# A change to a kernel

A Trainium2 kernel in raw Bass. Each change is traced through the code before it is run; then its result is given, and at the end why.

## The inputs

The reference program's inputs, by name, type and shape:

~~~text
x: float32 [64, 64, 1024]
cond_512: float32 [64, 128]
L0_cond_weights: float32 [4, 64, 64, 3]
L0_cond_biases: float32 [4, 64]
L0_cond_mod_w: float32 [4, 64, 128]
L0_cond_mod_b: float32 [4, 64]
L1_cond_weights: float32 [4, 64, 64, 3]
L1_cond_biases: float32 [4, 64]
L1_cond_mod_w: float32 [4, 64, 128]
L1_cond_mod_b: float32 [4, 64]
L2_cond_weights: float32 [4, 64, 64, 3]
L2_cond_biases: float32 [4, 64]
L2_cond_mod_w: float32 [4, 64, 128]
L2_cond_mod_b: float32 [4, 64]
L3_cond_weights: float32 [4, 64, 64, 3]
L3_cond_biases: float32 [4, 64]
L3_cond_mod_w: float32 [4, 64, 128]
L3_cond_mod_b: float32 [4, 64]
~~~

## The kernel

This version passes the check below. Parts that the changes do not touch are left out, as marked.

~~~python
from contextlib import ExitStack
import numpy as np
import concourse.bass as bass
from concourse import mybir
F32 = mybir.dt.float32
F32R = mybir.dt.float32r
ALU = mybir.AluOpType
ACT = mybir.ActivationFunctionType
IDENT = ACT.Identity
NB, C, L, SD = 64, 64, 1024, 128
NBLK, NLAY, K = 4, 4, 3
NL = NBLK * NLAY
SCALE = 1.0 / float(np.sqrt(C * K ** 2))
EPS = 1e-8
M = L // 2
XW = M + 1
ZPAD = 2
GS = 8
NG = NB // GS
NR = 3
QS = 4
STEPS = [(2 * (p // (2 * NBLK)) + p % 2, (p // 2) % NBLK) for p in range(NG * NBLK)]
NS = len(STEPS)
NN = NS * GS
NQ = NN // QS
V_LEAD, G_LEAD = 6, 4
EDGE_SLOTS = (3, 4, 6, 7)
SETUP_SLOTS = (0, 1, 2, 5)
NJ = 7
ALLBLUR = [1, 6, 15, 20, 15, 6, 1]
ZP, OP, VG, EP = 0, 2, 4, 6
# ... lines 32 to 40 left out
def build(nc, x, style, weights, biases, mod_w, mod_b, ident_d, coef_d, out):
    ctx = ExitStack()
    with ctx:
        def sb(name, shape, dt=F32):
            return ctx.enter_context(nc.sbuf_tensor(name, shape, dt))
        def sem(name):
            return ctx.enter_context(nc.semaphore(name))
        ps = ctx.enter_context(nc.psum_tensor("ps", [128, 8, 512], F32))
        wT = sb("wT", [128, NL, K, C])
        w1nat = sb("w1nat", [C, NBLK, C * K])
        w0f = sb("w0f", [128, NBLK, 4, C])
        w3f = sb("w3f", [128, NBLK, 2, C])
        w2l = sb("w2l", [128, NBLK, 4, C])
        rh = sb("rh", [128, NBLK, NJ, C], F32R)
        rl = sb("rl", [128, NBLK, NJ, C], F32R)
# ... lines 56 to 59 left out
        X = sb("X", [128, NR * GS, XW])
        raw = [sb(f"raw{i}", [128, 2 * XW]) for i in range(2)]
        ot = [sb(f"ot{i}", [128, L]) for i in range(2)]
# ... lines 63 to 85 left out
        en = sb("en", [128, 2, GS, 2])
        def xcols(lo, n):
            return X[:, 2 * GS:3 * GS, :].rearrange("p s m -> p (s m)")[:, lo:lo + n]
        LC = NLAY * C
        wnat = xcols(0, NL * C * K)[0:C].rearrange("p (l w) -> p l w", l=NL)
        wsq = xcols(0, LC * K)[C:128].rearrange("p (l t c) -> p l t c", l=NLAY, t=K)
        wsum = wsq[:, :, 0, :]
        ssq = xcols(LC * K, LC)[C:128].rearrange("p (l b) -> p l b", l=NLAY)
        sall, dall, var, tmp = (xcols(NL * C * K + i * LC, LC).rearrange("p (l b) -> p l b", l=NLAY) for i in range(4))
        mwn = ot[0][:, :].rearrange("p (l d) -> p l d", l=NL // 2)
        mwT = ot[0][:, :].rearrange("p (l c) -> p l c", l=NL)
        rf = [ot[1][:, i * NJ * C:(i + 1) * NJ * C].rearrange("p (j c) -> p j c", j=NJ) for i in range(2)]
        ident = ot[1][:, 2 * NJ * C:2 * NJ * C + 128]
        style_n = ot[1][0:NB, 0:SD]
        vecn = ot[1][0:2 * NL, SD:SD + 128]
        misc = sb("misc", [128, 2 * NB + 2 * NL + NJ * K])
        styleT = misc[:, 0:NB]
        beta = misc[:, NB:2 * NB]
        vec = misc[:, 2 * NB:2 * NB + 2 * NL]
        coef = misc[:, 2 * NB + 2 * NL:2 * NB + 2 * NL + NJ * K]
        bv = xcols(LC * K + LC, 2 * NB)[C:128].rearrange("p (i b) -> p i b", i=2)
        s = {n: sem(f"s_{n}") for n in [
            "c_small",
            "tr0", "vec",
            "tr", "wT", "Sp", "sq", "Dp", "var", "rcp", "sqrt", "bp1", "bv1", "bv2", "bp2", "tabs",
            "rt", "wl", "dve_set", "z0",
            "xcopy", "xhi", "xlo", "conv0", "zhi", "zlo", "convg", "xnew",
            "w3q", "w0q", "w0h", "w0l", "V", "vf", "vh", "vl", "G", "gp", "gh", "gl",
# ... lines 114 to 116 left out
        s_raw = [sem(f"s_raw{i}") for i in range(2)]
        s_out = [sem(f"s_out{i}") for i in range(2)]
        def where(n):
            st, i = divmod(n, GS)
            g, k = STEPS[st]
            return st, k, g * GS + i, (g % NR) * GS + i
        def nth(b, k):
            g, i = divmod(b, GS)
            return STEPS.index((g, k)) * GS + i
        def loads_at(n):
            st, i = divmod(n, GS)
            if st + 2 < NS and STEPS[st + 2][1] == 0 and STEPS[st + 2][0] >= 2:
                return STEPS[st + 2][0] * GS + i
            return None
        def v_at(n):
            q, i = divmod(n + V_LEAD, QS)
            return q if i == 0 and 0 <= q < NQ else None
        def g_at(n):
            q, i = divmod(n + G_LEAD, QS)
            return q if i == 0 and 0 <= q < NQ else None
        def edge_at(n):
            st, i = divmod(n, GS)
            if -4 <= n < 0:
                return 0, n + 4
            return (st + 1, EDGE_SLOTS.index(i)) if n >= 0 and i in EDGE_SLOTS and st + 1 < NS else (None, None)
        def setup_at(n):
            st, i = divmod(n, GS)
            if n >= 0 and st % 2 == 0 and i in SETUP_SLOTS and st // 2 + 1 < NBLK:
                return st // 2 + 1, SETUP_SLOTS.index(i)
            if n >= 0 and st % 2 == 1 and i == 0 and st // 2 + 1 < NBLK:
                return st // 2 + 1, 4
            return None, None
        FIRST = -V_LEAD
        block = ctx.enter_context(nc.Block())
        @block.sync
        def _(sp):
            def load(b):
                r = raw[b % 2]
                if b >= 2:
                    sp.wait_ge(s["xcopy"], b - 1)
                else:
                    sp.wait_ge(s["z0"], 1)
                sp.dma_start(r[0:C, 1:L + 1], x[b]).then_inc(s_raw[b % 2], 16)
                sp.dma_start(r[C:128, 0:L], x[b]).then_inc(s_raw[b % 2], 16)
            def store(j):
                n = nth(2 * j + 1, NBLK - 1)
                sp.wait_ge(s["xnew"], n + 1)
                sp.wait_ge(s["oed"], 2 * j + 2)
                sp.dma_start(out[2 * j:2 * j + 2].rearrange("b c t -> (b c) t"), ot[j % 2][:, :]) \
                    .then_inc(s_out[j % 2], 16)
            sp.dma_start(ident, ident_d).then_inc(s["c_small"], 16)
            sp.dma_start(coef, coef_d).then_inc(s["c_small"], 16)
            sp.dma_start(style_n, style).then_inc(s["c_small"], 16)
            for k in range(NBLK):
                for h in range(2):
                    sp.dma_start(vecn[4 * k:4 * k + 4, h * C:(h + 1) * C], mod_b[k]).then_inc(s["c_small"], 16)
                    sp.dma_start(vecn[NL + 4 * k:NL + 4 * k + 4, h * C:(h + 1) * C], biases[k]).then_inc(s["c_small"], 16)
            for b in range(2 * GS):
                load(b)
            for n in range(NN + 1):
                if n < NN and loads_at(n) is not None:
                    load(loads_at(n))
                if n >= 1 and n % 2 == 0 and where(n - 1)[1] == NBLK - 1:
                    store(where(n - 1)[2] // 2)
            for i in range(2):
                sp.wait_ge(s_out[i], 16 * (NB // 4))
        @block.tensor
        def _(pe):
            fl = ps[:, EP:EP + 2, :].rearrange("p k n -> p (k n)")
            def setup(k, stage):
                if stage == 0:
                    pe.wait_ge(s_w[k], 48)
                    if k >= 1:
                        pe.wait_ge(s["ov"], 2 * k - 1)
                    for j in range(2):
                        pe.transpose(fl[:, j * 128:j * 128 + 128], mwn[:, 2 * k + j, :], ident)
                    for l in range(NLAY):
                        w = wnat[:, 4 * k + l, :].rearrange("p (i t) -> p i t", t=K)
                        for t in range(K):
                            a = 4 * C + (l * K + t) * C
                            for h in range(2):
                                m = pe.matmul(fl[h * C:(h + 1) * C, a:a + C], w[:, :, t], ident[0:C, 0:C],
                                              start=True, stop=True, skip_group_check=True)
                    m.then_inc(s["tr"], 1)
                elif stage == 1:
                    pe.wait_ge(s["wT"], k + 1)
                    for l in range(NLAY):
                        for h in range(2):
                            m = pe.matmul(fl[h * C:(h + 1) * C, l * NB:(l + 1) * NB], mwT[:, 4 * k + l, :], styleT,
                                          start=True, stop=True, skip_group_check=True)
                    m.then_inc(s["Sp"], 1)
                elif stage == 2:
                    pe.wait_ge(s["sq"], k + 1)
                    for l in range(NLAY):
                        for h in range(2):
                            m = pe.matmul(fl[h * C:(h + 1) * C, 512 + l * NB:512 + (l + 1) * NB], wsum[:, l, :], ssq[:, l, :],
                                          start=True, stop=True, skip_group_check=True)
                    m.then_inc(s["Dp"], 1)
                elif stage == 3:
                    pe.wait_ge(s["bv1"], k + 1)
                    for t in range(K):
                        m = pe.matmul(fl[C:128, 0:NB], wT[C:128, 4 * k + 2, t, :], bv[:, 0, :],
                                      start=(t == 0), stop=(t == K - 1), skip_group_check=True)
                    m.then_inc(s["bp1"], 1)
                else:
                    pe.wait_ge(s["bv2"], k + 1)
                    if k >= 1:
                        pe.wait_ge(s["ov"], 2 * k)
                    for h in range(2):
                        for t in range(K):
                            m = pe.matmul(fl[h * C:(h + 1) * C, 512:512 + NB], wT[C:128, 4 * k + 3, t, :], bv[:, 1, :],
                                          start=(t == 0), stop=(t == K - 1), skip_group_check=True)
                    m.then_inc(s["bp2"], 1)
            pe.wait_ge(s["c_small"], 19 * 16)
            pe.transpose(ps[:, 0, 0:NB], style_n, ident[0:NB, 0:NB])
            pe.transpose(ps[:, 0, 64:64 + 2 * NL], vecn, ident[0:2 * NL, 0:2 * NL]).then_inc(s["tr0"], 1)
            for stage in range(5):
                if stage == 1:
                    pe.wait_ge(s["vec"], 1)
                setup(0, stage)
            pe.wait_ge(s["z0"], 2)
            def products(out_ap, ah, al, bh, bl, first, last):
                pe.matmul(out_ap, ah, bh, start=first, stop=False, skip_group_check=True)
                pe.matmul(out_ap, ah, bl, start=False, stop=False, skip_group_check=True)
                return pe.matmul(out_ap, al, bh, start=False, stop=last, skip_group_check=True)
            def conv0(n):
                q, i, b = n // QS, n % QS, n % 2
                pe.wait_ge(s["xlo"], n + 1)
                if i == 0:
                    pe.wait_ge(s["w0l"], q + 1)
                if n >= 2:
                    pe.wait_ge(s["zlo"], n - 1)
                for d in range(2):
                    w = slice(d * 128, d * 128 + 128)
                    m = products(ps[:, ZP + b, :], w0h[q % 2][:, i, w], w0l[q % 2][:, i, w],
                                 xh[b][:, d:d + M], xl[b][:, d:d + M], d == 0, d == 1)
                m.then_inc(s["conv0"], 1)
            def convg(n):
# ... lines 255 to 258 left out
                if n >= 2:
                    pe.wait_ge(s["xnew"], n - 1)
                for j, d in enumerate((1, 0, -1, -2)):
                    c = slice(ZPAD + d, ZPAD + d + M)
# ... lines 263 to 265 left out
            def v_products(q):
                k = STEPS[q * QS // GS][1]
                pe.wait_ge(s["w3q"], q + 1)
                pe.wait_ge(s["wl"], k + 1)
                if q >= 1:
                    pe.wait_ge(s["gp"], q)
# ... lines 272 to 275 left out
                pe.matmul(ps[:, VG + 1, 0:QS * C].rearrange("p (s c) -> p s c", s=QS), l2, w3q[:, 1, :, :],
                          start=True, stop=True, skip_group_check=True).then_inc(s["V"], 1)
            def g_products(q):
                k = STEPS[q * QS // GS][1]
                pe.wait_ge(s["vl"], q + 1)
                pe.wait_ge(s["rt"], k + 1)
                seen = set()
                for jw in range(NJ - 1):
                    for sg in range(4):
                        for o in range(3):
                            if 4 * sg - 2 * o - 6 != 2 * jw - 8:
                                continue
                            sr = 3 - sg
                            bank, at = VG + sr // 2, (sr % 2) * QS * C
                            m = products(ps[:, bank, at:at + QS * C],
                                         rh[:, k, jw:jw + 2, :], rl[:, k, jw:jw + 2, :],
                                         vh[:, o, :, :], vl[:, o, :, :],
                                         bank not in seen, False)
                            seen.add(bank)
                m.then_inc(s["G"], 1)
            def edge(st, stage):
# ... lines 297 to 299 left out
                if stage < 3:
                    pe.wait_ge(s[("sq", "tabs" if st % 2 == 0 else "var", "bv2")[stage]], started)
                base = ps[0:C, bank, :]
                if stage == 0:
# ... lines 304 to 309 left out
                elif stage == 1:
# ... lines 311 to 316 left out
                    pe.matmul(odd, w1[:, :, 1], ze[:, :, :, 1:6], start=False, stop=True,
                              skip_group_check=True).then_inc(s["uE"], 1)
                elif stage == 2:
                    pe.wait_ge(s["ye"], st + 1)
# ... lines 321 to 333 left out
            for n in range(FIRST, NN):
                if 0 <= n + 1 < NN:
                    conv0(n + 1)
                k, stage = setup_at(n)
                if k is not None:
                    setup(k, stage)
                if g_at(n) is not None:
                    g_products(g_at(n))
                st, stage = edge_at(n)
# ... lines 343 to 351 left out
        def _(act):
# ... lines 353 to 356 left out
                              weights[k].rearrange("l o i t -> o l (i t)")).then_inc(s_w[k], 16)
                act.dma_start(w1nat[:, k, :], weights[k][1].rearrange("o i t -> o (i t)")).then_inc(s_w[k], 16)
            fl = ps[:, EP:EP + 2, :].rearrange("p k n -> p (k n)")
            def setup(k, stage):
                if stage == 0:
                    act.wait_ge(s["tr"], k + 1)
                    act.activation(mwT[:, 4 * k:4 * k + 4, :].rearrange("p l c -> p (l c)"), fl[:, 0:4 * C], ACT.Copy)
                    act.activation(wT[:, 4 * k:4 * k + 4, :, :].rearrange("p l t c -> p (l t c)"), fl[:, 4 * C:16 * C],
                                   ACT.Copy).then_inc(s["wT"], 1)
                elif stage == 2:
                    act.wait_ge(s["rcp"], k + 1)
                    act.activation(dall, tmp, ACT.Sqrt).then_inc(s["sqrt"], 1)
            for stage in range(5):
                setup(0, stage)
            act.wait_ge(s["tabs"], 1)
            act.wait_ge(s["wl"], 1)
            act.wait_ge(s["z0"], 2)
            def xhi(n):
                st, k, b, sl = where(n)
                if k == 0:
                    act.wait_ge(s["xcopy"], b + 1)
                else:
                    act.wait_ge(s["xnew"], n - 2 * GS + 1)
                    act.wait_ge(s["eap"], st - 1)
                if n >= 2:
                    act.wait_ge(s["conv0"], n - 1)
                act.activation(xh[n % 2][:, 0:XW], X[:, sl, :], IDENT, bias=Bk[:, k, b:b + 1]).then_inc(s["xhi"], 1)
            def zhi(n):
                st, k, b, sl = where(n)
# ... lines 386 to 390 left out
            def xb(n):
                st, k, b, sl = where(n)
                act.wait_ge(s["xlo"], n + 1)
                act.wait_ge(s["en"], st + 1)
                act.activation(X[:, sl, :], X[:, sl, :], IDENT, bias=Bk[:, NBLK, b:b + 1]).then_inc(s["xb"], 1)
            def w0hi(q):
                st, k, b, sl = where(q * QS)
                act.wait_ge(s["wl"], k + 1)
                if q >= 1:
                    act.wait_ge(s["w0l"], q)
                for i in range(QS):
                    ins = act.activation(w0q[:, i, :], w0f[:, k, :, :].rearrange("p j c -> p (j c)"), ACT.Copy,
                                         scale=tab["S0"][:, k, b + i:b + i + 1])
                ins.then_inc(s["w0q"], 1)
                act.wait_ge(s["w0q"], q + 1)
                if q >= 2:
                    act.wait_ge(s["conv0"], QS * (q - 1))
                act.activation(w0h[q % 2][:, :, :], w0q[:, :, :], ACT.Copy).then_inc(s["w0h"], 1)
            def vhi(q):
                act.wait_ge(s["vf"], q + 1)
                if q >= 1:
                    act.wait_ge(s["G"], q)
                act.activation(vh[:, :, :, :], vf[:, :, :, :], ACT.Copy).then_inc(s["vh"], 1)
            def ghi(q):
                act.wait_ge(s["gp"], q + 1)
                if q >= 2:
                    act.wait_ge(s["convg"], QS * (q - 1))
                for h in (slice(0, 2), slice(2, 4)):
                    act.activation(gh[q % 2][:, h, :, :], gp[:, h, :, :], ACT.Copy).then_inc(s["gh"], 1)
            xhi(0)
            for n in range(FIRST, NN):
# ... lines 422 to 426 left out
                    xhi(n + 2)
                if v_at(n - 1) is not None:
                    vhi(v_at(n - 1))
                k, stage = setup_at(n)
                if k is not None:
                    setup(k, stage)
                if n >= 0 and where(n)[1] == NBLK - 1:
                    xb(n)
                if g_at(n) is not None:
                    w0hi(g_at(n))
        @block.vector
        def _(dve):
            chain = [0]
            def link(ins):
                chain[0] += 1
                ins.then_inc(s["dve_set"], 1)
                dve.wait_ge(s["dve_set"], chain[0])
            def bc(a, n):
                return a.unsqueeze(2).broadcast_to([a.shape[0], a.shape[1], n])
            fl = ps[:, EP:EP + 2, :].rearrange("p k n -> p (k n)")
            def setup(k, stage):
                T = {n: t[:, k, :] for n, t in tab.items()}
                mb, bi = vec[:, 4 * k:4 * k + 4], [vec[:, NL + 4 * k + l:NL + 4 * k + l + 1] for l in range(NLAY)]
                def ch(a):
                    return a.broadcast_to([128, NB])
                if stage == 0:
                    dve.wait_ge(s["wT"], k + 1)
                    w = wT[C:128, 4 * k:4 * k + 4, :, :]
                    link(dve.tensor_tensor(wsq, w, w, ALU.mult))
                    link(dve.tensor_tensor(wsum, wsq[:, :, 0, :], wsq[:, :, 1, :], ALU.add))
                    link(dve.tensor_tensor(wsum, wsum, wsq[:, :, 2, :], ALU.add))
                elif stage == 1:
                    dve.wait_ge(s["Sp"], k + 1)
                    link(dve.tensor_tensor(sall, fl[:, 0:4 * NB].rearrange("p (l b) -> p l b", l=NLAY), bc(mb, NB), ALU.add))
                    dve.tensor_tensor(ssq, sall[C:128], sall[C:128], ALU.mult).then_inc(s["sq"], 1)
                elif stage == 2:
                    dve.wait_ge(s["Dp"], k + 1)
                    dve.tensor_scalar(var, fl[:, 512:512 + 4 * NB].rearrange("p (l b) -> p l b", l=NLAY),
                                      SCALE * SCALE, EPS, ALU.mult, ALU.add).then_inc(s["var"], 1)
                    dve.wait_ge(s["var"], k + 1)
                    dve.reciprocal(tmp, var).then_inc(s["rcp"], 1)
                    dve.wait_ge(s["sqrt"], k + 1)
                    link(dve.tensor_tensor(tmp, dall, dall, ALU.mult))
                    link(dve.tensor_tensor(tmp, tmp, var, ALU.mult))
                    link(dve.tensor_scalar(tmp, tmp, -0.5 * SCALE, 1.5 * SCALE, ALU.mult, ALU.add))
                    link(dve.tensor_tensor(dall, dall, tmp, ALU.mult))
                    dve.scalar_tensor_tensor(tmp[:, 0, :], var[:, 0, :], 1.0 / (SCALE * SCALE), dall[:, 0, :],
                                             ALU.mult, ALU.mult)
                    dve.tensor_copy(T["S0"], sall[:, 0, :])
                    dve.tensor_tensor(T["T1"], dall[:, 0, :], dall[:, 1, :], ALU.mult)
                    dve.tensor_tensor(T["E1"], sall[:, 2, :], sall[:, 1, :], ALU.mult)
                    dve.tensor_tensor(T["E2"], sall[:, 3, :], dall[:, 2, :], ALU.mult)
                    dve.tensor_copy(T["D3"], dall[:, 3, :])
                    dve.tensor_tensor(T["ub"], sall[:, 2, :], ch(bi[1]), ALU.mult)
                    link(dve.tensor_tensor(T["sbb"], sall[:, 3, :], ch(bi[2]), ALU.mult))
                    link(dve.tensor_tensor(T["bz"], tmp[:, 0, :], ch(bi[0]), ALU.mult))
                    dve.tensor_scalar(bv[:, 0, :], T["ub"][C:128], 2.0, None, ALU.mult).then_inc(s["bv1"], 1)
                elif stage == 3:
                    dve.wait_ge(s["bp1"], k + 1)
                    link(dve.tensor_tensor(bv[:, 1, :], fl[C:128, 0:NB], T["E2"][C:128], ALU.mult))
                    dve.tensor_tensor(bv[:, 1, :], bv[:, 1, :], T["sbb"][C:128], ALU.add).then_inc(s["bv2"], 1)
                else:
                    dve.wait_ge(s["bp2"], k + 1)
                    link(dve.tensor_tensor(T["c3"], fl[:, 512:512 + NB], T["D3"], ALU.mult))
                    link(dve.tensor_tensor(beta, T["c3"], ch(bi[3]), ALU.add))
                    link(dve.tensor_scalar(T["c3"], T["c3"], -1.0, None, ALU.mult))
                    link(dve.tensor_tensor(Bk[:, k + 1, :], Bk[:, k, :], beta, ALU.add))
                    dve.tensor_scalar(nBk[:, k + 1, :], Bk[:, k + 1, :], -1.0, None, ALU.mult).then_inc(s["tabs"], 1)
            def setup_r(k):
                for t in range(K):
                    cf = bc(coef.rearrange("p (j t) -> p j t", t=K)[:, :, t], C)
                    w = wT[:, 4 * k + 1, t, :].unsqueeze(1).broadcast_to([128, NJ, C])
                    link(dve.tensor_tensor(rf[min(t, 1)], w, cf, ALU.mult))
                    if t:
                        link(dve.tensor_tensor(rf[0], rf[0], rf[1], ALU.add))
                link(dve.tensor_copy(rh[:, k, :, :], rf[0]))
                ins = dve.tensor_tensor(rl[:, k, :, :], rf[0], rh[:, k, :, :].bitcast(F32), ALU.subtract)
                ins.then_inc(s["rt"], 1)
            link(dve.memset(Bk[:, 0, :], 0.0))
            dve.memset(gp[:, :, :, :], 0.0)
            dve.wait_ge(s["tr0"], 1)
            link(dve.tensor_copy(styleT, ps[:, 0, 0:NB]))
            dve.tensor_copy(vec, ps[:, 0, 64:64 + 2 * NL]).then_inc(s["vec"], 1)
            dve.wait_ge(s["vec"], 1)
            for stage in range(5):
                setup(0, stage)
            setup_r(0)
            dve.wait_ge(s["z0"], 2)
            def xlo(n):
                st, k, b, sl = where(n)
                dve.wait_ge(s["xhi"], n + 1)
                dve.scalar_tensor_tensor(xl[n % 2][:, 0:XW], X[:, sl, :], Bk[:, k, b:b + 1],
                                         xh[n % 2][:, 0:XW].bitcast(F32), ALU.add, ALU.subtract).then_inc(s["xlo"], 1)
            def zlo(n):
                st, k, b, sl = where(n)
                dve.wait_ge(s["zhi"], n + 1)
                dve.scalar_tensor_tensor(zl[n % 2][:, ZPAD:ZPAD + M], ps[:, ZP + n % 2, :], tab["bz"][:, k, b:b + 1],
                                         zh[n % 2][:, ZPAD:ZPAD + M].bitcast(F32), ALU.add, ALU.subtract) \
                    .then_inc(s["zlo"], 1)
            def xnew(n):
                st, k, b, sl = where(n)
                dve.wait_ge(s["convg"], n + 1)
                dve.wait_ge(s["en"], st + 1)
                o = ps[:, OP + n % 2, :]
                if k < NBLK - 1:
                    dve.scalar_tensor_tensor(X[:, sl, 1:M], o[:, 1:M], tab["D3"][:, k, b:b + 1], X[:, sl, 1:M],
                                             ALU.mult, ALU.add).then_inc(s["xnew"], 1)
                    return
                dve.wait_ge(s["xb"], b + 1)
# ... lines 536 to 541 left out
                dve.scalar_tensor_tensor(t[:, 2:L - 2:2], o[C:128, 1:M - 1], tab["D3"][C:128, k, b:b + 1],
                                         X[C:128, sl, 1:M - 1], ALU.mult, ALU.add).then_inc(s["xnew"], 1)
            def vfull(q):
                st, k, b, sl = where(q * QS)
# ... lines 546 to 551 left out
            def vlo(q):
                dve.wait_ge(s["vh"], q + 1)
                dve.tensor_tensor(vl[:, :, :, :], vf[:, :, :, :], vh[:, :, :, :].bitcast(F32),
                                  ALU.subtract).then_inc(s["vl"], 1)
# ... lines 556 to 573 left out
            def edge(st, stage):
                g, k = STEPS[st]
                b = g * GS
                base = ps[0:C, EP + stage % 2, :]
                def t(name, n):
                    return tab[name][0:C, k, b:b + GS].unsqueeze(2).unsqueeze(3).broadcast_to([C, GS, 2, n])
                if stage == 0:
                    dve.wait_ge(s["zE"], st + 1)
                    dve.tensor_tensor(ze[:, :, :, 1:6], base[:, 0:GS * 10].rearrange("p (s e t) -> p s e t", s=GS, e=2),
                                      t("bz", 5), ALU.add).then_inc(s["zv"], 1)
                elif stage == 1:
                    dve.wait_ge(s["uE"], st + 1)
                    dve.tensor_tensor(ue[:, :, :, 1:12:2], base[:, 0:GS * 12].rearrange("p (s e t) -> p s e t", s=GS, e=2),
                                      t("E1", 6), ALU.mult)
                    dve.tensor_tensor(ue[:, :, :, 2:12:2], base[:, GS * 12:GS * 22].rearrange("p (s e t) -> p s e t", s=GS, e=2),
                                      t("E1", 5), ALU.mult).then_inc(s["uv"], 1)
                elif stage == 2:
                    dve.wait_ge(s["sE"], st + 1)
                    sv_ = base[:, 0:GS * 12].rearrange("p (s e t) -> p s e t", s=GS, e=2)
                    for e in range(2):
                        ins = dve.scalar_tensor_tensor(se[:, :, e, 2 - 2 * e:8 - 2 * e], sv_[:, :, e, :], 0.25,
                                                       tab["E2"][0:C, k, b:b + GS].unsqueeze(2).broadcast_to([C, GS, 6]),
                                                       ALU.mult, ALU.mult)
                    ins.then_inc(s["sv"], 1)
                else:
                    dve.wait_ge(s["oE"], st + 1)
                    o = ps[:, EP + 1, 0:GS * 4].rearrange("p (s t) -> p s t", s=GS)
                    dve.scalar_tensor_tensor(oe[:, :, :, :].rearrange("p s e t -> p s (e t)"), o, 0.125,
                                             tab["D3"][:, k, b:b + GS].unsqueeze(2).broadcast_to([128, GS, 4]),
                                             ALU.mult, ALU.mult) \
                        .then_inc(s["ov"], 1)
            xlo(0)
            for n in range(FIRST, NN):
# ... lines 607 to 611 left out
                    zlo(n + 1)
                if v_at(n - 1) is not None:
                    vlo(v_at(n - 1))
                k, stage = setup_at(n)
                if k is not None:
                    setup(k, stage)
                    if stage == 3:
                        setup_r(k)
                st, stage = edge_at(n)
                if st is not None:
                    edge(st, stage)
# ... lines 623 to 629 left out
        def _(pool):
            counts, open_ = {}, {}
            def sig(ins, name="chp", by=1):
                ins.then_inc(s[name], by)
                counts[name] = open_[name] = counts.get(name, 0) + by
            def fence():
                for name, n in open_.items():
                    pool.wait_ge(s[name], n)
                open_.clear()
            def link(ins):
                sig(ins)
                fence()
# ... lines 642 to 646 left out
            for a in (xe, ze, ue, ye, se):
                link(pool.memset(a[:, :, :, :], 0.0))
            sig(pool.memset(w0f[:, :, :, :], 0.0), "z0")
            sig(pool.memset(w3f[:, :, :, :], 0.0))
            link(pool.memset(w2l[:, :, :, :], 0.0))
            for a in (zh[0], zh[1], zl[0], zl[1]):
                link(pool.memset(a[:, :].bitcast(F32), 0.0))
            sig(pool.memset(en[:, :, :, :], 0.0), "z0")
            def setup(k):
                pool.wait_ge(s["wT"], k + 1)
                fence()
                lo, hi = slice(0, C), slice(C, 128)
                w = wnat[:, 4 * k + 2, :].rearrange("p (i t) -> p t i", t=K)
                moves = [(lo, w2l[lo, k, 0], w[:, 0]), (lo, w2l[lo, k, 1], w[:, 1]), (lo, w2l[lo, k, 2], w[:, 2]),
                         (hi, w2l[hi, k, 1], w[:, 0]), (hi, w2l[hi, k, 2], w[:, 1]), (hi, w2l[hi, k, 3], w[:, 2])]
                w = {l: wT[:, 4 * k + l, :, :] for l in (0, 3)}
                moves += [(h, w0f[h, k, slot], w[0][h, t]) for h, slot, t in
                          ((lo, 0, 0), (lo, 2, 2), (lo, 3, 1), (hi, 0, 1), (hi, 1, 0), (hi, 3, 2))]
                moves += [(h, w3f[h, k, slot], w[3][h, t]) for h, slot, t in ((lo, 0, 0), (lo, 1, 2), (hi, 0, 1))]
                for half in (lo, hi):
                    for h, dst, src in moves:
                        if h == half:
                            sig(pool.tensor_copy(dst, src))
                    fence()
                sig(pool.memset(b1[:, 0, 0, 0:1], 0.0), "wl")
                fence()
            setup(0)
            pool.wait_ge(s["tabs"], 1)
            def xcopy(b):
                pool.wait_ge(s_raw[b % 2], 32 * (b // 2 + 1))
                if b >= NR * GS:
                    pool.wait_ge(s["xnew"], nth(b - NR * GS, NBLK - 1) + 1)
                sl = (b // GS % NR) * GS + b % GS
                sig(pool.tensor_copy(X[:, sl, :], raw[b % 2][:, 0:2 * XW:2]), "xcopy")
            def w3s(q):
                st, k, b, sl = where(q * QS)
                if q >= 1:
                    pool.wait_ge(s["V"], q)
                e = tab["E2"][:, k, b:b + QS].unsqueeze(1).unsqueeze(3).broadcast_to([128, 2, QS, C])
                w = w3f[:, k, :, :].unsqueeze(2).broadcast_to([128, 2, QS, C])
                sig(pool.tensor_tensor(w3q[:, :, :, :], w, e, ALU.mult), "w3q")
            def w0lo(q):
                pool.wait_ge(s["w0h"], q + 1)
                sig(pool.tensor_tensor(w0l[q % 2][:, :, :], w0q[:, :, :], w0h[q % 2][:, :, :].bitcast(F32),
                                   ALU.subtract), "w0l")
# ... lines 692 to 696 left out
            def x_ends(st):
                g, k = STEPS[st]
                return X[:, (g % NR) * GS:(g % NR + 1) * GS, :]
            def edge_x(st):
                g, k = STEPS[st]
                b = g * GS
                if k == 0:
                    pool.wait_ge(s["xcopy"], b + GS)
                else:
                    pool.wait_ge(s["xnew"], GS * (st - 1))
                    pool.wait_ge(s["eap"], st - 1)
                if st >= 1:
                    pool.wait_ge(s["zE"], st)
# ... lines 710 to 719 left out
                sig(pool.tensor_tensor(xf, xf, tab["S0"][0:C, k, b:b + GS].unsqueeze(2).broadcast_to([C, GS, 14]),
                                   ALU.mult), "xe")
            def edge_z(st):
                g, k = STEPS[st]
                b = g * GS
# ... lines 725 to 774 left out
            def edge_apply(st):
                g, k = STEPS[st]
                b = g * GS
                pool.wait_ge(s["xnew"], GS * (st + 1))
                xv, ev = x_ends(st), en[:, st % 2, :, :]
                fence()
# ... lines 781 to 784 left out
                    sig(pool.tensor_copy(xv[0:C, :, 0], nBk[0:C, k + 1, b:b + GS]), "eap")
# ... lines 786 to 788 left out
            def finish(n):
                st, k, b, sl = where(n)
                pool.wait_ge(s["en"], st + 1)
                j = b // 2
                if j >= 2:
                    pool.wait_ge(s_out[j % 2], 16 * (j // 2))
                t = ot[j % 2][(b % 2) * C:(b % 2 + 1) * C, :]
                ev = en[:, st % 2, b % GS, :]
                fence()
                link(pool.tensor_copy(t[:, 0:L - 1:L - 2], ev[C:128]))
                sig(pool.tensor_copy(t[:, 1:L:L - 2], ev[0:C]), "oed")
                fence()
            w3s(0)
            for b in range(GS):
                xcopy(b)
            for n in range(FIRST, NN):
                st, i = divmod(n, GS)
                if n >= 0:
                    if STEPS[st][1] == NBLK - 1:
                        finish(n)
                    if loads_at(n) is not None:
                        xcopy(loads_at(n))
                    if n < 2:
                        for b in range(GS + 4 * n, GS + 4 * n + 4):
                            xcopy(b)
                    if i == 1 and setup_at(n)[0] is not None:
                        setup(setup_at(n)[0])
                if n < 0:
                    for at, stage in ((-5, edge_x), (-4, edge_z), (-3, edge_u), (-2, edge_s), (-1, edge_o)):
                        if n == at:
                            stage(0)
                if n >= 1 and n % GS == 1 and st >= 1:
# ... lines 821 to 831 left out
def kernel(**inputs):
# ... lines 833 to 836 left out
    def dram(name, a):
        a = np.ascontiguousarray(a)
        arrays[name] = a
        return nc.dram_tensor(name, a.shape, mybir.dt.from_np(a.dtype), kind="ExternalInput").ap()
    x = dram("x_in", inputs["x"])
    style = dram("style_in", inputs["cond_512"])
    weights, biases, mod_w, mod_b = (
        [dram(f"{what}{k}_in", inputs[f"L{k}_cond_{what}"]) for k in range(NBLK)]
        for what in ("weights", "biases", "mod_w", "mod_b"))
    ident_d = dram("ident_in", np.eye(128, dtype=np.float32))
    coef_d = dram("coef_in", blur_table())
    out = nc.dram_tensor("out_x", (NB, C, L), F32, kind="ExternalOutput").ap()
# ... lines 849 to 852 left out
~~~

## The check

Each version is built for the chip and then run in the instruction-level simulator with its race detector on. The run must end, and the outputs must be finite and agree with the reference within bounds. A version can fail by a data race, a semaphore race, a deadlock, NaN or inf, wrong values, a read of memory that it has not written, or a refusal by the build. The simulator fills memory that was never written with NaN and refuses most reads of bytes that still belong to an earlier tile. The race detector takes semaphore waits and drains, with what follows from them, as order. Queue order serves between TensorE's matmuls and transposes, except in the row-tile case below; on another engine it does not order a compute instruction's write after an earlier compute instruction's read, whatever the distance. It also counts as data races, when nothing orders them, two engines on one PSUM bank and 32-partition quadrant, reads included; two matmuls from different row tiles of one tiling mode into one bank and quadrant; and two Pool instructions in which different Q7 cores both read or both write the same 16 partitions, the cores being counted from each operand's start partition. A wait on an engine's compute instruction covers its earlier compute instructions. Most reads of SBUF or PSUM bytes last written under another tensor's name are refused, padding included.

## Change 1, to the kernel above

~~~diff
--- before.py
+++ after.py
@@ -25,7 +25,8 @@
 NQ = NN // QS
 V_LEAD, G_LEAD = 6, 4
 EDGE_SLOTS = (3, 4, 6, 7)
-SETUP_SLOTS = (0, 1, 2, 5)
+SETUP_SLOTS = {0: (0,), 1: (1,), 2: (2,), 3: ("newton",), 4: ("tables",), 5: (3,), 6: ("R0",), 7: ("R1",), 8: (4,),
+               9: ("R2",), 10: ("R3",)}
 NJ = 7
 ALLBLUR = [1, 6, 15, 20, 15, 6, 1]
 ZP, OP, VG, EP = 0, 2, 4, 6
@@ -97,7 +98,7 @@
         rf = [ot[1][:, i * NJ * C:(i + 1) * NJ * C].rearrange("p (j c) -> p j c", j=NJ) for i in range(2)]
         ident = ot[1][:, 2 * NJ * C:2 * NJ * C + 128]
         style_n = ot[1][0:NB, 0:SD]
-        vecn = ot[1][0:2 * NL, SD:SD + 128]
+        vecn = ot[1][0:2 * NL, SD:SD + C]
         misc = sb("misc", [128, 2 * NB + 2 * NL + NJ * K])
         styleT = misc[:, 0:NB]
         beta = misc[:, NB:2 * NB]
@@ -107,7 +108,7 @@
         s = {n: sem(f"s_{n}") for n in [
             "c_small",
             "tr0", "vec",
-            "tr", "wT", "Sp", "sq", "Dp", "var", "rcp", "sqrt", "bp1", "bv1", "bv2", "bp2", "tabs",
+            "tr", "wT", "Sp", "sq", "Dp", "var", "rcp", "sqrt", "bp1", "bv1", "bv2", "bp2", "tabs", "w03",
             "rt", "wl", "dve_set", "z0",
             "xcopy", "xhi", "xlo", "conv0", "zhi", "zlo", "convg", "xnew",
             "w3q", "w0q", "w0h", "w0l", "V", "vf", "vh", "vl", "G", "gp", "gh", "gl",
@@ -140,12 +141,10 @@
                 return 0, n + 4
             return (st + 1, EDGE_SLOTS.index(i)) if n >= 0 and i in EDGE_SLOTS and st + 1 < NS else (None, None)
         def setup_at(n):
-            st, i = divmod(n, GS)
-            if n >= 0 and st % 2 == 0 and i in SETUP_SLOTS and st // 2 + 1 < NBLK:
-                return st // 2 + 1, SETUP_SLOTS.index(i)
-            if n >= 0 and st % 2 == 1 and i == 0 and st // 2 + 1 < NBLK:
-                return st // 2 + 1, 4
-            return None, None
+            if n == -5:
+                return 0, (3, 4)
+            k, i = n // (2 * GS) + 1, n % (2 * GS)
+            return (k, SETUP_SLOTS.get(i, ())) if 0 <= n and k < NBLK else (None, ())
         FIRST = -V_LEAD
         block = ctx.enter_context(nc.Block())
         @block.sync
@@ -165,12 +164,11 @@
                 sp.dma_start(out[2 * j:2 * j + 2].rearrange("b c t -> (b c) t"), ot[j % 2][:, :]) \
                     .then_inc(s_out[j % 2], 16)
             sp.dma_start(ident, ident_d).then_inc(s["c_small"], 16)
-            sp.dma_start(coef, coef_d).then_inc(s["c_small"], 16)
             sp.dma_start(style_n, style).then_inc(s["c_small"], 16)
             for k in range(NBLK):
-                for h in range(2):
-                    sp.dma_start(vecn[4 * k:4 * k + 4, h * C:(h + 1) * C], mod_b[k]).then_inc(s["c_small"], 16)
-                    sp.dma_start(vecn[NL + 4 * k:NL + 4 * k + 4, h * C:(h + 1) * C], biases[k]).then_inc(s["c_small"], 16)
+                sp.dma_start(vecn[4 * k:4 * k + 4, :], mod_b[k]).then_inc(s["c_small"], 16)
+                sp.dma_start(vecn[NL + 4 * k:NL + 4 * k + 4, :], biases[k]).then_inc(s["c_small"], 16)
+            sp.dma_start(coef, coef_d).then_inc(s["c_small"], 16)
             for b in range(2 * GS):
                 load(b)
             for n in range(NN + 1):
@@ -183,6 +181,8 @@
         @block.tensor
         def _(pe):
             fl = ps[:, EP:EP + 2, :].rearrange("p k n -> p (k n)")
+            def twice(a):
+                return a.unsqueeze(1).broadcast_to([a.shape[0], 2, a.shape[1]])
             def setup(k, stage):
                 if stage == 0:
                     pe.wait_ge(s_w[k], 48)
@@ -194,23 +194,20 @@
                         w = wnat[:, 4 * k + l, :].rearrange("p (i t) -> p i t", t=K)
                         for t in range(K):
                             a = 4 * C + (l * K + t) * C
-                            for h in range(2):
-                                m = pe.matmul(fl[h * C:(h + 1) * C, a:a + C], w[:, :, t], ident[0:C, 0:C],
-                                              start=True, stop=True, skip_group_check=True)
+                            m = pe.matmul(fl[:, a:a + C], twice(w[:, :, t]), ident[0:C, 0:C],
+                                          start=True, stop=True, skip_group_check=True)
                     m.then_inc(s["tr"], 1)
                 elif stage == 1:
                     pe.wait_ge(s["wT"], k + 1)
                     for l in range(NLAY):
-                        for h in range(2):
-                            m = pe.matmul(fl[h * C:(h + 1) * C, l * NB:(l + 1) * NB], mwT[:, 4 * k + l, :], styleT,
-                                          start=True, stop=True, skip_group_check=True)
+                        m = pe.matmul(fl[:, l * NB:(l + 1) * NB], twice(mwT[:, 4 * k + l, :]), styleT,
+                                      start=True, stop=True, skip_group_check=True)
                     m.then_inc(s["Sp"], 1)
                 elif stage == 2:
                     pe.wait_ge(s["sq"], k + 1)
                     for l in range(NLAY):
-                        for h in range(2):
-                            m = pe.matmul(fl[h * C:(h + 1) * C, 512 + l * NB:512 + (l + 1) * NB], wsum[:, l, :], ssq[:, l, :],
-                                          start=True, stop=True, skip_group_check=True)
+                        m = pe.matmul(fl[:, 512 + l * NB:512 + (l + 1) * NB], twice(wsum[:, l, :]), ssq[:, l, :],
+                                      start=True, stop=True, skip_group_check=True)
                     m.then_inc(s["Dp"], 1)
                 elif stage == 3:
                     pe.wait_ge(s["bv1"], k + 1)
@@ -222,15 +219,17 @@
                     pe.wait_ge(s["bv2"], k + 1)
                     if k >= 1:
                         pe.wait_ge(s["ov"], 2 * k)
-                    for h in range(2):
-                        for t in range(K):
-                            m = pe.matmul(fl[h * C:(h + 1) * C, 512:512 + NB], wT[C:128, 4 * k + 3, t, :], bv[:, 1, :],
-                                          start=(t == 0), stop=(t == K - 1), skip_group_check=True)
+                    for t in range(K):
+                        m = pe.matmul(fl[:, 512:512 + NB], twice(wT[C:128, 4 * k + 3, t, :]), bv[:, 1, :],
+                                      start=(t == 0), stop=(t == K - 1), skip_group_check=True)
                     m.then_inc(s["bp2"], 1)
-            pe.wait_ge(s["c_small"], 19 * 16)
+            pe.wait_ge(s["c_small"], (3 + 2 * NBLK) * 16)
             pe.transpose(ps[:, 0, 0:NB], style_n, ident[0:NB, 0:NB])
-            pe.transpose(ps[:, 0, 64:64 + 2 * NL], vecn, ident[0:2 * NL, 0:2 * NL]).then_inc(s["tr0"], 1)
-            for stage in range(5):
+            for h in range(2):
+                m = pe.matmul(ps[h * C:(h + 1) * C, 0, NB:NB + 2 * NL], vecn, ident[0:2 * NL, 0:2 * NL],
+                              start=True, stop=True, skip_group_check=True)
+            m.then_inc(s["tr0"], 1)
+            for stage in range(3):
                 if stage == 1:
                     pe.wait_ge(s["vec"], 1)
                 setup(0, stage)
@@ -334,9 +333,10 @@
             for n in range(FIRST, NN):
                 if 0 <= n + 1 < NN:
                     conv0(n + 1)
-                k, stage = setup_at(n)
-                if k is not None:
-                    setup(k, stage)
+                k, stages = setup_at(n)
+                for stage in stages:
+                    if stage in range(5):
+                        setup(k, stage)
                 if g_at(n) is not None:
                     g_products(g_at(n))
                 st, stage = edge_at(n)
@@ -357,19 +357,39 @@
                               weights[k].rearrange("l o i t -> o l (i t)")).then_inc(s_w[k], 16)
                 act.dma_start(w1nat[:, k, :], weights[k][1].rearrange("o i t -> o (i t)")).then_inc(s_w[k], 16)
             fl = ps[:, EP:EP + 2, :].rearrange("p k n -> p (k n)")
+            def xcopy(b):
+                act.wait_ge(s_raw[b % 2], 32 * (b // 2 + 1))
+                if b >= NR * GS:
+                    act.wait_ge(s["xnew"], nth(b - NR * GS, NBLK - 1) + 1)
+                    act.wait_ge(s["eap"], nth(b - NR * GS, NBLK - 1) // GS)
+                sl = (b // GS % NR) * GS + b % GS
+                act.activation(X[:, sl, :], raw[b % 2][:, 0:2 * XW:2], ACT.Copy).then_inc(s["xcopy"], 1)
             def setup(k, stage):
                 if stage == 0:
                     act.wait_ge(s["tr"], k + 1)
                     act.activation(mwT[:, 4 * k:4 * k + 4, :].rearrange("p l c -> p (l c)"), fl[:, 0:4 * C], ACT.Copy)
                     act.activation(wT[:, 4 * k:4 * k + 4, :, :].rearrange("p l t c -> p (l t c)"), fl[:, 4 * C:16 * C],
                                    ACT.Copy).then_inc(s["wT"], 1)
+                elif stage == 1:
+                    act.wait_ge(s["wT"], k + 1)
+                    if k == 0:
+                        act.wait_ge(s["z0"], 1)
+                    lo, hi = slice(0, C), slice(C, 128)
+                    for h, dst, l, t in ((lo, w0f[:, k, 0], 0, 0), (lo, w0f[:, k, 2], 0, 2), (lo, w0f[:, k, 3], 0, 1),
+                                         (hi, w0f[:, k, 0], 0, 1), (hi, w0f[:, k, 1], 0, 0), (hi, w0f[:, k, 3], 0, 2),
+                                         (lo, w3f[:, k, 0], 3, 0), (lo, w3f[:, k, 1], 3, 2), (hi, w3f[:, k, 0], 3, 1)):
+                        ins = act.activation(dst[h], wT[h, 4 * k + l, t, :], ACT.Copy)
+                    ins.then_inc(s["w03"], 1)
                 elif stage == 2:
                     act.wait_ge(s["rcp"], k + 1)
                     act.activation(dall, tmp, ACT.Sqrt).then_inc(s["sqrt"], 1)
-            for stage in range(5):
-                setup(0, stage)
-            act.wait_ge(s["tabs"], 1)
-            act.wait_ge(s["wl"], 1)
+            for b in range(4):
+                xcopy(b)
+            setup(0, 0)
+            setup(0, 1)
+            setup(0, 2)
+            for b in range(4, GS):
+                xcopy(b)
             act.wait_ge(s["z0"], 2)
             def xhi(n):
                 st, k, b, sl = where(n)
@@ -395,7 +415,8 @@
                 act.activation(X[:, sl, :], X[:, sl, :], IDENT, bias=Bk[:, NBLK, b:b + 1]).then_inc(s["xb"], 1)
             def w0hi(q):
                 st, k, b, sl = where(q * QS)
-                act.wait_ge(s["wl"], k + 1)
+                act.wait_ge(s["bv1"], k + 1)
+                act.wait_ge(s["w03"], k + 1)
                 if q >= 1:
                     act.wait_ge(s["w0l"], q)
                 for i in range(QS):
@@ -427,11 +448,18 @@
                     xhi(n + 2)
                 if v_at(n - 1) is not None:
                     vhi(v_at(n - 1))
-                k, stage = setup_at(n)
-                if k is not None:
-                    setup(k, stage)
+                k, stages = setup_at(n)
+                for stage in stages:
+                    if stage in (0, 1, 2):
+                        setup(k, stage)
                 if n >= 0 and where(n)[1] == NBLK - 1:
                     xb(n)
+                if n >= 0 and loads_at(n) is not None:
+                    xcopy(loads_at(n))
+                if n in (-5, -3, -2, -1):
+                    at = GS + 2 * (-5, -3, -2, -1).index(n)
+                    xcopy(at)
+                    xcopy(at + 1)
                 if g_at(n) is not None:
                     w0hi(g_at(n))
         @block.vector
@@ -465,11 +493,13 @@
                                       SCALE * SCALE, EPS, ALU.mult, ALU.add).then_inc(s["var"], 1)
                     dve.wait_ge(s["var"], k + 1)
                     dve.reciprocal(tmp, var).then_inc(s["rcp"], 1)
+                elif stage == "newton":
                     dve.wait_ge(s["sqrt"], k + 1)
                     link(dve.tensor_tensor(tmp, dall, dall, ALU.mult))
                     link(dve.tensor_tensor(tmp, tmp, var, ALU.mult))
                     link(dve.tensor_scalar(tmp, tmp, -0.5 * SCALE, 1.5 * SCALE, ALU.mult, ALU.add))
                     link(dve.tensor_tensor(dall, dall, tmp, ALU.mult))
+                elif stage == "tables":
                     dve.scalar_tensor_tensor(tmp[:, 0, :], var[:, 0, :], 1.0 / (SCALE * SCALE), dall[:, 0, :],
                                              ALU.mult, ALU.mult)
                     dve.tensor_copy(T["S0"], sall[:, 0, :])
@@ -481,6 +511,17 @@
                     link(dve.tensor_tensor(T["sbb"], sall[:, 3, :], ch(bi[2]), ALU.mult))
                     link(dve.tensor_tensor(T["bz"], tmp[:, 0, :], ch(bi[0]), ALU.mult))
                     dve.tensor_scalar(bv[:, 0, :], T["ub"][C:128], 2.0, None, ALU.mult).then_inc(s["bv1"], 1)
+                elif stage in ("R0", "R1", "R2"):
+                    t = int(stage[1])
+                    w = wT[:, 4 * k + 1, t, :].unsqueeze(1).broadcast_to([128, NJ, C])
+                    link(dve.tensor_tensor(rf[min(t, 1)], w, bc(coef.rearrange("p (j t) -> p j t", t=K)[:, :, t], C),
+                                           ALU.mult))
+                    if t:
+                        link(dve.tensor_tensor(rf[0], rf[0], rf[1], ALU.add))
+                elif stage == "R3":
+                    link(dve.tensor_copy(rh[:, k, :, :], rf[0]))
+                    dve.tensor_tensor(rl[:, k, :, :], rf[0], rh[:, k, :, :].bitcast(F32),
+                                      ALU.subtract).then_inc(s["rt"], 1)
                 elif stage == 3:
                     dve.wait_ge(s["bp1"], k + 1)
                     link(dve.tensor_tensor(bv[:, 1, :], fl[C:128, 0:NB], T["E2"][C:128], ALU.mult))
@@ -492,25 +533,14 @@
                     link(dve.tensor_scalar(T["c3"], T["c3"], -1.0, None, ALU.mult))
                     link(dve.tensor_tensor(Bk[:, k + 1, :], Bk[:, k, :], beta, ALU.add))
                     dve.tensor_scalar(nBk[:, k + 1, :], Bk[:, k + 1, :], -1.0, None, ALU.mult).then_inc(s["tabs"], 1)
-            def setup_r(k):
-                for t in range(K):
-                    cf = bc(coef.rearrange("p (j t) -> p j t", t=K)[:, :, t], C)
-                    w = wT[:, 4 * k + 1, t, :].unsqueeze(1).broadcast_to([128, NJ, C])
-                    link(dve.tensor_tensor(rf[min(t, 1)], w, cf, ALU.mult))
-                    if t:
-                        link(dve.tensor_tensor(rf[0], rf[0], rf[1], ALU.add))
-                link(dve.tensor_copy(rh[:, k, :, :], rf[0]))
-                ins = dve.tensor_tensor(rl[:, k, :, :], rf[0], rh[:, k, :, :].bitcast(F32), ALU.subtract)
-                ins.then_inc(s["rt"], 1)
             link(dve.memset(Bk[:, 0, :], 0.0))
             dve.memset(gp[:, :, :, :], 0.0)
             dve.wait_ge(s["tr0"], 1)
             link(dve.tensor_copy(styleT, ps[:, 0, 0:NB]))
-            dve.tensor_copy(vec, ps[:, 0, 64:64 + 2 * NL]).then_inc(s["vec"], 1)
+            dve.tensor_copy(vec, ps[:, 0, NB:NB + 2 * NL]).then_inc(s["vec"], 1)
             dve.wait_ge(s["vec"], 1)
-            for stage in range(5):
+            for stage in (0, 1, 2, "newton", "tables", "R0", "R1", "R2", "R3"):
                 setup(0, stage)
-            setup_r(0)
             dve.wait_ge(s["z0"], 2)
             def xlo(n):
                 st, k, b, sl = where(n)
@@ -612,11 +642,9 @@
                     zlo(n + 1)
                 if v_at(n - 1) is not None:
                     vlo(v_at(n - 1))
-                k, stage = setup_at(n)
-                if k is not None:
+                k, stages = setup_at(n)
+                for stage in stages:
                     setup(k, stage)
-                    if stage == 3:
-                        setup_r(k)
                 st, stage = edge_at(n)
                 if st is not None:
                     edge(st, stage)
@@ -659,10 +687,6 @@
                 w = wnat[:, 4 * k + 2, :].rearrange("p (i t) -> p t i", t=K)
                 moves = [(lo, w2l[lo, k, 0], w[:, 0]), (lo, w2l[lo, k, 1], w[:, 1]), (lo, w2l[lo, k, 2], w[:, 2]),
                          (hi, w2l[hi, k, 1], w[:, 0]), (hi, w2l[hi, k, 2], w[:, 1]), (hi, w2l[hi, k, 3], w[:, 2])]
-                w = {l: wT[:, 4 * k + l, :, :] for l in (0, 3)}
-                moves += [(h, w0f[h, k, slot], w[0][h, t]) for h, slot, t in
-                          ((lo, 0, 0), (lo, 2, 2), (lo, 3, 1), (hi, 0, 1), (hi, 1, 0), (hi, 3, 2))]
-                moves += [(h, w3f[h, k, slot], w[3][h, t]) for h, slot, t in ((lo, 0, 0), (lo, 1, 2), (hi, 0, 1))]
                 for half in (lo, hi):
                     for h, dst, src in moves:
                         if h == half:
@@ -671,15 +695,10 @@
                 sig(pool.memset(b1[:, 0, 0, 0:1], 0.0), "wl")
                 fence()
             setup(0)
-            pool.wait_ge(s["tabs"], 1)
-            def xcopy(b):
-                pool.wait_ge(s_raw[b % 2], 32 * (b // 2 + 1))
-                if b >= NR * GS:
-                    pool.wait_ge(s["xnew"], nth(b - NR * GS, NBLK - 1) + 1)
-                sl = (b // GS % NR) * GS + b % GS
-                sig(pool.tensor_copy(X[:, sl, :], raw[b % 2][:, 0:2 * XW:2]), "xcopy")
             def w3s(q):
                 st, k, b, sl = where(q * QS)
+                pool.wait_ge(s["bv1"], k + 1)
+                pool.wait_ge(s["w03"], k + 1)
                 if q >= 1:
                     pool.wait_ge(s["V"], q)
                 e = tab["E2"][:, k, b:b + QS].unsqueeze(1).unsqueeze(3).broadcast_to([128, 2, QS, C])
@@ -799,22 +818,15 @@
                 sig(pool.tensor_copy(t[:, 1:L:L - 2], ev[0:C]), "oed")
                 fence()
             w3s(0)
-            for b in range(GS):
-                xcopy(b)
             for n in range(FIRST, NN):
                 st, i = divmod(n, GS)
                 if n >= 0:
                     if STEPS[st][1] == NBLK - 1:
                         finish(n)
-                    if loads_at(n) is not None:
-                        xcopy(loads_at(n))
-                    if n < 2:
-                        for b in range(GS + 4 * n, GS + 4 * n + 4):
-                            xcopy(b)
-                    if i == 1 and setup_at(n)[0] is not None:
+                    if 1 in setup_at(n)[1]:
                         setup(setup_at(n)[0])
                 if n < 0:
-                    for at, stage in ((-5, edge_x), (-4, edge_z), (-3, edge_u), (-2, edge_s), (-1, edge_o)):
+                    for at, stage in ((-6, edge_x), (-4, edge_z), (-3, edge_u), (-2, edge_s), (-1, edge_o)):
                         if n == at:
                             stage(0)
                 if n >= 1 and n % GS == 1 and st >= 1:
~~~

### Trace

1. Diff hunks in order.
 - `SETUP_SLOTS` becomes a table over 16 slots, with string stages for VectorE.
 - `vecn` narrows to 64 columns of `ot[1]`.
 - The semaphore `w03` is new.
 - `setup_at` returns tuples and gives (0, (3, 4)) at n = -5.
 - SP: `vecn` is loaded once per block side, and `coef` moves to the end of the small loads.
 - PE: `twice` makes M = 128 stationaries for stages 0, 1, 2 and 4 (banks 6 and 7); `vecn` is transposed by two matmuls into bank 0; only stages 0 to 2 run before the loop.
 - ACT: takes `xcopy` (writes `X`), and a stage 1 that writes `w0f` and `w3f`; `w0hi` waits on `bv1` and `w03`.
 - DVE: stage 2 is split into 2, "newton" and "tables"; `setup_r` becomes R0 to R3.
 - Pool: loses the `w0f`/`w3f` copies, its `xcopy` and the wait on `tabs`; `w3s` waits on `bv1` and `w03`; `edge_x` moves to n = -6.

2. Small loads. There are one `ident`, one `style_n`, 2 × 4 vector loads and one `coef`, so 11 DMAs. PE waits for `(3 + 2 * NBLK) * 16` = 176 = 11 × 16. The full count is awaited, so all have landed. `vecn` is `ot[1][0:32, 128:192]`, and both halves of the matmul read exactly those bytes. Outputs are `ps[0:64, 0, 64:96]` and `ps[64:128, 0, 64:96]`, which `vec` then reads. The second matmul's `start` clears bits but not data, and nothing accumulates there. This closes.

3. Slots. For k = 1, n = 0..10 gives 0, 1, 2, newton, tables, 3, R0, R1, 4, R2, R3. PE stages stay at 0, 1, 2, 5, 8, the last being slot 0 of the next step as before. For k = 3 they run at n = 32..42. For n = 48 the formula gives k = 4, which `k < NBLK` rejects. First use of k = 1 in `w0hi` is q = 4 at n = 12, after tables at n = 4. `g_products(12)` at n = 44 needs R3 of k = 3, traced at n = 42. This closes.

4. `twice` operands. Could M = 128 from row 64 meet another row tile in one bank? Stage 0 writes banks 6 and 7 from rows 0..63; stage 2 writes bank 7 from rows 64..127. Between them stands `pe.wait_ge(s["sq"], k + 1)`, which follows `Sp`, `wT` and `tr`, so stage 0 is complete. Stage 4 writes bank 7 after `bv2`, which follows `Dp`; for k ≥ 1 it also waits `ov >= 2 * k`, covering the edges of steps 0..2k-1. The bank accesses printed here are closed by semaphores. `edge` on PE is partly left out.

5. `xcopy` on ACT and the aliasing in `X` slots 16..23. Before the loop b = 0..7 go to slots 0..7; n = -5, -3, -2, -1 add pairs 8,9 / 10,11 / 12,13 / 14,15, so the order is sequential and `xcopy` counts are right. The first write over `wnat`, `wsq`, `sall` is b = 16 at n = 48. Could Pool's last `wnat` read, in `setup(3)` at n = 33, still be pending? `xb(48)` comes first on ACT and waits `en >= 7`; Pool increments `en` for step 6 after that setup, whose own `fence` has run. DVE's edge work at n = 43..47 follows R3. On the printed lines this closes; the bodies of `edge_o` and parts of `edge` are left out.

6. Startup cycle? ACT's first four copies need `s_raw`; SP's loads 0 and 1 need `z0 >= 1`, which Pool raises without waiting for ACT in the printed lines, and later loads need `xcopy >= b - 1`. PE stages 0 to 2 need DMA, `wT`, `vec`, `sq`. DVE tables need `sqrt`, from ACT `setup(0, 2)`. PE stages 3 and 4 at n = -5 need `bv1`, already raised, and `bv2`, raised by DVE at n = -5. Pool's `edge_x(0)` needs `xcopy >= 8`, reached before ACT's loop. No cycle is found.

7. ACT's stage 1 for k = 0, a new writer of memory that Pool zeroes. ACT writes the list ending in `(lo, w3f[:, k, 0], 3, 0), (lo, w3f[:, k, 1], 3, 2), (hi, w3f[:, k, 0], 3, 1)`, and its guard is
 `act.wait_ge(s["z0"], 1)`.
 Pool's lines are
 `sig(pool.memset(w0f[:, :, :, :], 0.0), "z0")`
 `sig(pool.memset(w3f[:, :, :, :], 0.0))`
 `link(pool.memset(w2l[:, :, :, :], 0.0))`
 and much later `sig(pool.memset(en[:, :, :, :], 0.0), "z0")`. In the printed lines the first increment of `z0` is attached to the `w0f` memset. It covers that and earlier Pool instructions. The `w3f` memset comes after it and raises only `chp`, which ACT never waits on. Any `z0` increment in the left-out Pool lines could only make a count of 1 arrive earlier still.

8. Does something else order the `w3f` memset before ACT? Question: which Pool event has ACT absorbed by then?
 - `xcopy(0..3)` waits on `s_raw`; the SP loads wait on `z0 >= 1` and on ACT's own `xcopy`.
 - `setup(0, 0)` waits `tr`, from PE, which waits on `c_small` (SP loads with no wait before them) and `s_w[0]` (ACT's own DMAs).
 - `wT` is ACT's own increment.
 - PE's `z0 >= 2` wait stands after `setup(0, stage)`; ACT's and DVE's stand after their setups too.
 - DVE's route (`tr0`, `vec`, `wT`) contains no Pool wait.
 - Pool's `setup(0)` fences its memsets, but only on Pool, and `wl` is no longer awaited by ACT before its writes.
 So the earliest edge from Pool past the `w3f` memset to ACT is `z0 >= 2`, after the copies. The Trainium skill's big-picture page says engines run in parallel and synchronise only through semaphores; nothing holds ACT back here. Both touch `w3f[:, 0, 0]` on all 128 partitions and `w3f[0:64, 0, 1]`: two writes, unordered. In the former code Pool made both, with `fence()` between them; that order left with the removed `moves` lines.

9. Is `w0f` also exposed? Its memset carries the first printed `z0`, so `z0 >= 1` closes it. For k ≥ 1, ACT has passed `z0 >= 2`, so later blocks of `w3f` are ordered.

10. Readers. `w3s` waits `w03 >= k + 1` before reading `w3f`, and `bv1` before `E2`; `w0hi` waits the same pair. If the memset landed late, weights would be zeroed and values wrong, but with the copies waiting on PE and DMA the memset likely lands first in time. The detector judges order, not luck, so the unordered pair is reported regardless.

11. Weighing. Deadlock, shapes, counts and aliasing closed on the printed lines. The pair Pool `memset(w3f)` against ACT's three copies into `w3f[:, 0]` is unordered on every schedule. The forecast is a data race at startup; wrong values are only a possible consequence.

Verdict before the run: it fails with a data race (chance of passing: 4 in 100).

### Result

The version was refused by the build.

~~~text
AssertionError: matmul: the stationary operand (lhsT) lowers to [[12312, 64], [0, 2], [3, 64]], which must be a [K, M] pattern with exactly one free dimension (got 3 dims including the partition dim); slice or rearrange lhsT so its free dims merge (the compiler back end: "RHS AP can only have one free dimension")
  line 861, in kernel: build(nc, x, style, weights, biases, mod_w, mod_b, ident_d, coef_d, out)
  line 181, in build: @block.tensor
  line 235, in _: setup(0, stage)
  line 197, in setup: m = pe.matmul(fl[:, a:a + C], twice(w[:, :, t]), ident[0:C, 0:C],
~~~

## Trying a fix

The message refuses the stationary `twice(w[:, :, t])` of stage 0: 12312 = 24 × 513 is the row pitch of `X`, under which `wnat` lies; [0, 2] is the broadcast that `twice` adds, [3, 64] the stride over `K` taps. A step of 0 merges with [3, 64] only if it were 192, so two free dims remain. The change set this off by replacing the loop over `h` with `twice`. Stages 1, 2 and 4 make the same pattern and would be refused next. A repair has to supply one-free-dim stationaries: without a doubled copy in memory, one matmul per output half does that, as `vecn` already has. Separately, steps 7 and 8 found the unordered `w3f` memset; ACT must await the second `z0`, whose memset follows it.

~~~diff
--- before.py
+++ after.py
@@ -182,6 +182,4 @@
         def _(pe):
             fl = ps[:, EP:EP + 2, :].rearrange("p k n -> p (k n)")
-            def twice(a):
-                return a.unsqueeze(1).broadcast_to([a.shape[0], 2, a.shape[1]])
             def setup(k, stage):
                 if stage == 0:
@@ -195,18 +193,21 @@
                         for t in range(K):
                             a = 4 * C + (l * K + t) * C
-                            m = pe.matmul(fl[:, a:a + C], twice(w[:, :, t]), ident[0:C, 0:C],
-                                          start=True, stop=True, skip_group_check=True)
+                            for h in range(2):
+                                m = pe.matmul(fl[h * C:(h + 1) * C, a:a + C], w[:, :, t], ident[0:C, 0:C],
+                                              start=True, stop=True, skip_group_check=True)
                     m.then_inc(s["tr"], 1)
                 elif stage == 1:
                     pe.wait_ge(s["wT"], k + 1)
                     for l in range(NLAY):
-                        m = pe.matmul(fl[:, l * NB:(l + 1) * NB], twice(mwT[:, 4 * k + l, :]), styleT,
-                                      start=True, stop=True, skip_group_check=True)
+                        for h in range(2):
+                            m = pe.matmul(fl[h * C:(h + 1) * C, l * NB:(l + 1) * NB], mwT[:, 4 * k + l, :], styleT,
+                                          start=True, stop=True, skip_group_check=True)
                     m.then_inc(s["Sp"], 1)
                 elif stage == 2:
                     pe.wait_ge(s["sq"], k + 1)
                     for l in range(NLAY):
-                        m = pe.matmul(fl[:, 512 + l * NB:512 + (l + 1) * NB], twice(wsum[:, l, :]), ssq[:, l, :],
-                                      start=True, stop=True, skip_group_check=True)
+                        for h in range(2):
+                            m = pe.matmul(fl[h * C:(h + 1) * C, 512 + l * NB:512 + (l + 1) * NB], wsum[:, l, :], ssq[:, l, :],
+                                          start=True, stop=True, skip_group_check=True)
                     m.then_inc(s["Dp"], 1)
                 elif stage == 3:
@@ -220,7 +221,8 @@
                     if k >= 1:
                         pe.wait_ge(s["ov"], 2 * k)
-                    for t in range(K):
-                        m = pe.matmul(fl[:, 512:512 + NB], twice(wT[C:128, 4 * k + 3, t, :]), bv[:, 1, :],
-                                      start=(t == 0), stop=(t == K - 1), skip_group_check=True)
+                    for h in range(2):
+                        for t in range(K):
+                            m = pe.matmul(fl[h * C:(h + 1) * C, 512:512 + NB], wT[C:128, 4 * k + 3, t, :], bv[:, 1, :],
+                                          start=(t == 0), stop=(t == K - 1), skip_group_check=True)
                     m.then_inc(s["bp2"], 1)
             pe.wait_ge(s["c_small"], (3 + 2 * NBLK) * 16)
@@ -374,5 +376,5 @@
                     act.wait_ge(s["wT"], k + 1)
                     if k == 0:
-                        act.wait_ge(s["z0"], 1)
+                        act.wait_ge(s["z0"], 2)
                     lo, hi = slice(0, C), slice(C, 128)
                     for h, dst, l, t in ((lo, w0f[:, k, 0], 0, 0), (lo, w0f[:, k, 2], 0, 2), (lo, w0f[:, k, 3], 0, 1),
~~~

Each stationary now has one free dim of 64, and each half's last matmul still carries the single increment, so semaphore counts hold. Waiting for `z0 >= 2` orders the `w3f` memset before ACT's copies; in the printed lines Pool raises that count before it waits on any other engine, so no cycle arises. The remaining risk is the moved `xcopy` and the dropped `tabs` wait against left-out edge lines. Passing is more likely than not. Chance of passing: 77 in 100.

The patched version passed the check.

The run confirms that the patched version builds and passes; it was not run on a chip. It cures the refusal and gives up only the M = 128 folds. The `z0 >= 2` hunk was not tested alone and also holds ACT for later memsets. "each half's last matmul still carries the single increment" is false: only the last matmul issued carries it. Nor do stages 1, 2 and 4 make "the same pattern": their 64 elements have step 1, though [0, 2] in front of them leaves two free dimensions there too.

## Why change 1 failed

The rule is the builder's, in the message: outside DoubleRow, a stationary operand has exactly one free dimension, so a repeat put in front of the data must merge with it or be refused. Before the change, the loop over `h` passed each plain slice to both output halves and placed the duplication in `fl[h * C:(h + 1) * C, ...]`, so none of these stationary operands was broadcast.

The trace in hindsight. The forecast foresaw a failure but named the wrong one. Step 4 went wrong: "`twice` operands. Could M = 128 from row 64 meet another row tile in one bank?" It tested banks and row tiles and took for granted that PE accepts a repeated stationary operand. The pattern could be formed from the printed `unsqueeze(1)` and `broadcast_to`.

Steps 7 and 8 read the `w3f` pair correctly as far as the printed lines go: `act.wait_ge(s["z0"], 1)` does not cover the `w3f` memset. The failing version was never built, and the patched version waits for 2, so no run shows that race reported. Step 11 ranked it first because a build check on an operand was never considered. Its "Deadlock, shapes, counts and aliasing closed on the printed lines" is false for shapes: the stationary operand's pattern was never written out. Step 4 also says that stage 0 writes from rows 0..63; that holds for the `wnat` matmuls, but the two `mwn` transposes read all 128 rows into bank 6.

To carry over. When a change gives a matmul a new stationary operand, for example by broadcasting it to fold two matmuls into one, write out its [step, count] list and check that the free dimensions merge into one. A [0, 2] in front of a 64-element run of nonzero step does not merge with it, and this builder refuses it.
